# A change to a kernel

A Trainium2 kernel in raw Bass. Each change is traced through the code before it is run; then its result is given, and at the end why.

## The inputs

From the reference program:

~~~python
kernel_name = 'mk_xattn_seq_d1_seqx_r2_51e4e8'
~~~

The reference program's inputs, by name, type and shape:

~~~text
x: float32 [4, 2048, 640]
ctx_768: float32 [4, 154, 384]
L0_xattn_Wq: float32 [640, 640]
L0_xattn_Wk: float32 [384, 640]
L0_xattn_Wv: float32 [384, 640]
L0_xattn_Wq_ca: float32 [4, 640]
L0_xattn_Wk_ca: float32 [384, 640]
L0_xattn_Wv_ca: float32 [384, 640]
L0_xattn_Wout: float32 [640, 640]
L0_xattn_b_out: float32 [640]
~~~

## The kernel

This version passes the check below. Parts that the changes do not touch are left out, as marked.

~~~python
from contextlib import ExitStack
import numpy as np
import concourse.bass as bass
from concourse import mybir
F32 = mybir.dt.float32
F32R = mybir.dt.float32r
ACT = mybir.ActivationFunctionType
ALU = mybir.AluOpType
AX_X = mybir.AxisListType.X
B, S, HID = 4, 2048, 640
HEADS, DH = 8, 80
CAD, TOK, CTX = 384, 4, 154
KEYS = CTX - TOK
SCALE = float(DH) ** -0.5
P = 128
KT = HID // P
CT = CAD // P
CHUNK = 512
CHUNKS = S // CHUNK
ST = CHUNK // P
NST = S // P
VW = DH + 1
REM = KEYS - P
GRP = 4
KR = 120
VT = HEADS * KEYS // KR
VT_HALF = VT // 2
V_HEADS = [sorted({f // KEYS for f in (KR * n, KR * n + KR - 1)}) for n in range(VT_HALF)]
V_ORDER = [0, VT_HALF - 1, 3, 1, 2]
V_SHARED = [n for n in range(VT_HALF) if len(V_HEADS[n]) == 2]
ENC_W = max(KR * n % KEYS for n in range(VT_HALF)) + KR
HT = HEADS * TOK
HALF = HID // 2
BH = B * HT
ROW_OF = np.linspace(0, CAD - 1, S).astype(np.int64)
WIN0 = [int(ROW_OF[CHUNK * i]) for i in range(CHUNKS)]
WIN = max(int(ROW_OF[CHUNK * i + CHUNK - 1]) - WIN0[i] + 1 for i in range(CHUNKS))
TILE_HEADS = [[h for h in range(HEADS) if h * DH < (j + 1) * P and (h + 1) * DH > j * P] for j in range(KT)]
PAIRS = [(j, h) for j in range(KT) for h in TILE_HEADS[j]]
PAIR_AT = {jh: n for n, jh in enumerate(PAIRS)}
BANK_HEADS = [[0, 1, 2], [3, 4, 5], [6, 7]]
def score_runs():
    runs = []
    for bank, heads in enumerate(BANK_HEADS):
        for j in range(KT):
            own = [h for h in TILE_HEADS[j] if h in heads]
            if own:
                runs.append((bank, j, own[0], len(own)))
    return runs
RUNS = score_runs()
SLOTS = S // P
# ... lines 52 to 64 left out
                order.append(("gather", c + 1))
        order += [("o", s, 0), ("o", s, 1)]
    used, copied, use, bank = [0, 0], [0, 0], {}, 1
    for name in order:
        bank = name[2] if name[0] == "o" else 1 - bank
        use[name] = (bank, used[bank], copied[bank])
        used[bank] += 1
        copied[bank] += name[0] != "o"
    return use, used, copied
X_AT = [[0, 1], [2], [3, 4], []]
GATHER_AT = 2
T_USE, T_USED, T_COPIED = turns()
T_HIGH = {}
for _use in T_USE:
    if _use[0] == "q":
        T_HIGH[_use] = len(T_HIGH)
T_HIGHS = len(T_HIGH)
START = 1
GX = CHUNKS * KT
XC_LOADS = 4
XC_AT = [3, 3, 4, 4]
XT_RING = 9
XT_STORES = [sum(m % XT_RING == n for m in range(KT, GX)) for n in range(XT_RING)]
XT_NTH = [sum(k % XT_RING == m % XT_RING for k in range(KT, m + 1)) for m in range(GX)]
Q0_MM = 3 * KT
RUNG = 16
DIFF = TOK - 1
YW = HEADS * DIFF
GYW = YW + TOK
SW = GYW + 1
PHASES, GROUPS = 2, 4
UNITS = CHUNKS * CT * GROUPS
M_BANKS = 3
T_BANK = 2
E_BUFS = 2
UNITS_EARLY = 6
def unit_order():
    early, late = [], []
    for q in range(CHUNKS):
        units = [(ct, r) for ct in range(CT) for r in range(GROUPS)]
        early += [(0, q, ct, r) for ct, r in units]
        n = UNITS_EARLY if q + 2 < CHUNKS else 0
        early += [(1, q, ct, r) for ct, r in units[:n]]
        late += [(1, q, ct, r) for ct, r in units[n:]]
    return early + late, len(early)
UNIT_ORDER, PHASE0_UNITS = unit_order()
AFTER_TURNED, AFTER_PRODUCTS, AFTER_QUERIES = range(3)
TRIPLES = {8: (AFTER_TURNED, AFTER_QUERIES), 9: (AFTER_PRODUCTS,), 10: (AFTER_TURNED,), 11: (AFTER_TURNED,), 12: (AFTER_TURNED,),
           13: (AFTER_TURNED, AFTER_QUERIES), 14: (AFTER_PRODUCTS,), 15: (AFTER_TURNED,), 16: (AFTER_TURNED,), 17: (AFTER_TURNED,),
           18: (AFTER_TURNED, AFTER_QUERIES), 19: (AFTER_PRODUCTS,), 20: (AFTER_TURNED,)}
UNITS_BEFORE_SPLIT = 12
Q0_FILL = [0] * 8 + [4, 4, 3, 2, 2, 3, 3, 3, 3, 3, 3, 3, 3]
Q0_ENDS = (12, 17)
Q0_SPLIT, Q0_TURNED, Q0_TRIPLE = 9, 3, 5
UNITS_STEP = 3
def turned_pieces():
    order = []
    for m in range(GX):
        order.append(("x", m))
        if m > KT and m % KT == 2:
            order.append(("g", m // KT - 1))
    return order + [("g", CHUNKS - 1)]
PIECES = turned_pieces()
E_W = GROUPS * CAD
def constants():
    ident = np.eye(P, dtype=np.float32)
    head_of = np.zeros((P, KT, HEADS), np.float32)
    for j in range(KT):
        for p in range(P):
            head_of[p, j, (j * P + p) // DH] = 1
    block_of = np.zeros((1, 1), np.float32)
    pick = np.zeros((CHUNKS, WIN, CHUNK), np.float32)
    for s in range(S):
        pick[s // CHUNK, ROW_OF[s] - WIN0[s // CHUNK], s % CHUNK] = 1
    rem_of = np.zeros((KR, len(V_SHARED), 2), np.float32)
    for m, n in enumerate(V_SHARED):
        for p in range(KR):
            rem_of[p, m, (KR * n + p) // KEYS - V_HEADS[n][0]] = 1
    last_row = np.zeros((1, 1), np.float32)
    hi_lo = np.eye(2, dtype=np.float32)
    spread = np.zeros((1, 1), np.float32)
    return {"spread": spread, "ident": ident, "head_of": head_of, "block_of": block_of, "pick": pick, "rem_of": rem_of,
            "last_row": last_row, "hi_lo": hi_lo}
class Steps:
    def __init__(self, eng, sem, rounds, per_round):
        self.eng, self.sem, self.base, self.per_round, self.n = eng, sem, rounds * per_round, per_round, 0
    def done(self, instruction):
        instruction.then_inc(self.sem, 1)
        self.n += 1
        self.eng.wait_ge(self.sem, self.base + self.n)
    def close(self):
        assert self.n == self.per_round, (self.n, self.per_round)
def cross_attention(nc, x, ctx, Wq, Wk, Wv, Wq_ca, Wk_ca, Wv_ca, Wout, b_out,
                    c_ident, c_head_of, c_block_of, c_pick, c_rem_of, c_last_row, c_hi_lo, c_spread, out):
    with ExitStack() as stack:
        def sb(name, shape, dt=F32):
            return stack.enter_context(nc.sbuf_tensor(name, shape, dt))
        def sem(name):
            return stack.enter_context(nc.semaphore(name))
        ident = sb("ident", [P, P])
        head_of = sb("head_of", [P, KT, HEADS])
        rem_of = sb("rem_of", [KR, len(V_SHARED), 2])
        hi_lo = sb("hi_lo", [P, 2])
        wq_h, wq_l = sb("wq_h", [P, KT, HID], F32R), sb("wq_l", [P, KT, HID], F32R)
        wo_h, wo_l = sb("wo_h", [P, KT, HID], F32R), sb("wo_l", [P, KT, HID], F32R)
        vw2_b = sb("vw2_b", [3 * HT + 2, HID], F32R)
        vw2_all = nc.dram_tensor("vw2_all", (3, B * HT, HID), F32, kind="Internal").ap()
        gyw_b = sb("gyw_b", [P, len(PAIRS), GYW])
        gyw_all = nc.dram_tensor("gyw_all", (B, P, len(PAIRS) * GYW), F32, kind="Internal").ap()
        xc = sb("xc", [P, 2 * ST, HID])
        xt_h, xt_l = sb("xt_h", [P, KT, CHUNK], F32R), sb("xt_l", [P, KT, CHUNK], F32R)
        xt_raw = xt_l[:, :, :].bitcast(F32)
        xt_all = nc.dram_tensor("xt_all", (B * CHUNKS, P, KT * CHUNK), F32, kind="Internal").ap()
# ... lines 178 to 198 left out
        pick_all = nc.dram_tensor("pick_all", (CHUNKS, WIN, CHUNK), F32, kind="Internal").ap()
# ... lines 200 to 239 left out
        ps_t = stack.enter_context(nc.psum_tensor("ps_t", [P, 2, 512], F32))
        ps_s = stack.enter_context(nc.psum_tensor("ps_s", [P, 3, 512], F32))
        ps_w = stack.enter_context(nc.psum_tensor("ps_w", [P, 3, 512], F32))
        ps_t_flat = ps_t[:, :, :].rearrange("p a b -> p (a b)")
        ps_s_flat = ps_s[:, :, :].rearrange("p a b -> p (a b)")
        ps_w_flat = ps_w[:, :, :].rearrange("p a b -> p (a b)")
        su_small_in, su_misc_in, su_ca_in, su_wq_in, su_wout_in = (
            sem("su_small_in"), sem("su_misc_in"), sem("su_ca_in"), sem("su_wq_in"), sem("su_wout_in"))
# ... lines 248 to 265 left out
        xt_in, xt_high, xt_ready = sem("xt_in"), sem("xt_high"), sem("xt_ready")
        gx_turned, xt_copied, gx_used, y_copied, g_split, gt_full, g_ready = (
            sem("gx_turned"), sem("xt_copied"), sem("gx_used"), sem("y_copied"), sem("g_split"), sem("gt_full"),
            sem("g_ready"))
        max_full, max_free, cst_max, ca_full, ca_ready = (
            sem("max_full"), sem("max_free"), sem("cst_max"), sem("ca_full"), sem("ca_ready"))
        q0_full, q0_high, q0_free = sem("q0_full"), sem("q0_high"), sem("q0_free")
        sc_full, w_ready, w_used, sums_full, ssum_ready, z_full, z_done = (
            sem("sc_full"), sem("w_ready"), sem("w_used"), sem("sums_full"), sem("ssum_ready"), sem("z_full"),
            sem("z_done"))
        s2_ready, e2_ready, p2_ready = sem("s2_ready"), sem("e2_ready"), sem("p2_ready")
        pick_in, pick_out = sem("pick_in"), sem("pick_out")
        vw2_out, vw2_in, t_high = sem("vw2_out"), sem("vw2_in"), sem("t_high")
        t_full, t_free = [sem("t_full0"), sem("t_full1")], [sem("t_free0"), sem("t_free1")]
# ... lines 280 to 286 left out
        KV_LOADS = 5
        block = stack.enter_context(nc.Block())
        def bank_of(use):
            return T_USE[use][0]
        def filled(b, use):
            return b * T_USED[T_USE[use][0]] + T_USE[use][1] + 1
        def before(b, use):
            return START + b * T_COPIED[T_USE[use][0]] + T_USE[use][2]
        def copied(b, use):
            return before(b, use) + 1
        piece_bank = {piece: ps_t[:, n % 2, :] for n, piece in enumerate(PIECES)}
        score_banks = [ps_w[:, 0:2, 0:CAD], ps_t[:, 0:2, 0:CAD]]
        q0_banks = [ps_w[:, 2, :], ps_w[:, 2, :], ps_w[:, 2, :], ps_w[:, 0, :], ps_w[:, 2, :]]
        sums = ps_w[:, 2, 0:CAD]
        z_banks = [ps_s[0:WIN, 0, :], ps_w[0:WIN, 0, :]]
        def gy(bank):
            return ps_w[:, bank, 0:2 * HEADS * GYW].rearrange("p (t h n) -> p t h n", t=2, h=HEADS)
        def v_psum(n):
            wide = 2 * len(V_HEADS[n]) * DH
            bank = {1: ps_w[:, 0, :], 2: ps_w[:, 1, :], 3: ps_s[:, 2, :]}.get(n, ps_t[:, 1, :])
            at = 2 * DH if n == VT_HALF - 1 else 0
            return bank[0:KR, at:at + wide].rearrange("p (r n) -> p r n", r=2)
        def unit(u):
            return (*UNIT_ORDER[u], ps_s[:, u % M_BANKS, :])
        @block.sync
        def _(sp):
# ... lines 313 to 319 left out
            for b in range(B):
                def load_x(i, k):
                    sp.dma_start(xc[:, k * ST:(k + 1) * ST, :],
                                 x_rows[bass.ds(b * CHUNKS + i, 1)].rearrange("a p t n -> p (a t) n")).then_inc(xc_in[k], 16)
# ... lines 324 to 362 left out
                def load_xt(c):
                    sp.dma_start(xt_raw.rearrange("p k s -> p (k s)"),
                                 xt_all[bass.ds(b * CHUNKS + c, 1)].rearrange("a p n -> p (a n)")).then_inc(xt_in, 16)
                def load_pick(c):
                    use = ("gather", c - 1)
                    sp.wait_ge(t_full[bank_of(use)], filled(b, use))
                    sp.dma_start(pick[:, :].bitcast(F32), pick_all[c]).then_inc(pick_in, 16)
                sp.wait_ge(vw2_out, 16 * 3)
                for r in range(3):
                    sp.dma_start(vw2_b[r * HT:(r + 1) * HT, :].bitcast(F32), vw2_all[r, bass.ds(b * HT, HT), :]).then_inc(vw2_in, 16)
                sp.wait_ge(pick_out, 16)
                sp.dma_start(pick[:, :].bitcast(F32), pick_all[0]).then_inc(pick_in, 16)
                for c in range(1, CHUNKS):
                    if c > 1:
# ... lines 377 to 391 left out
        def _(pe):
            def mm(out, lhs, rhs, start, stop):
                return nc.tensor.matmul(out, lhs, rhs, start=start, stop=stop, skip_group_check=True)
            def mm3(out, lhs_h, lhs_l, rhs_h, rhs_l, start, stop):
                mm(out, lhs_h, rhs_h, start, False)
                mm(out, lhs_h, rhs_l, False, False)
                return mm(out, lhs_l, rhs_h, False, stop)
            def turned(out, in_):
                k = in_.shape[0]
                return nc.tensor.transpose(out, in_, ident[0:k, 0:k])
            def turn_wq(dst, j):
                for k in range(KT):
                    last = turned(dst[:, k * P:(k + 1) * P], stage_w[:, k, j * P:(j + 1) * P])
                last.then_inc(wq_turned, 1)
            pe.wait_ge(su_small_in, 16 * (B + 2))
            for c in range(CT):
                turned(ps_s[:, 2, c * B * TOK:(c + 1) * B * TOK], ca_rows[:, c * P:(c + 1) * P])
            for k in range(KT):
                at = CT * B * TOK + k * TOK
                last = turned(ps_s[:, 2, at:at + TOK], wqca_in[:, k * P:(k + 1) * P])
            last.then_inc(su_turned, 1)
            pe.wait_ge(su_turned_ready, 1)
            pe.wait_ge(su_ca_in, 16 * 2)
            for c in range(CT):
                for r, (w, lo, hi) in enumerate(((wk, 0, CAD), (wv, 0, CAD), (wk, CAD, HID), (wv, CAD, HID))):
                    last = mm(ps_w[32 * r:32 * (r + 1), 2, 0:hi - lo], ca_t[:, c, :], w[:, c, lo:hi], c == 0, c == CT - 1)
            last.then_inc(kv2_full, 1)
            pe.wait_ge(su_wq_in, 16)
# ... lines 420 to 423 left out
            for j in range(CT):
                k = P if j + CT < KT else 2 * 32
                last = turned(ps_s[:, 2, j * P:j * P + k], kv2_rows[0:k, j * P:(j + 1) * P])
            last.then_inc(kv2_turned, 1)
            pe.wait_ge(wq_copied, 1)
# ... lines 429 to 433 left out
            for kt in range(KT):
                for j in range(KT):
                    last = mm(ps_s[:, kt // 4, kt % 4 * BH:(kt % 4 + 1) * BH], wq_t[j][:, kt * P:(kt + 1) * P], k2_bd[:, j, :],
                              j == 0 and kt % 4 == 0, j == KT - 1)
            last.then_inc(m2_full, 1)
            pe.wait_ge(su_wout_in, 16)
            pe.wait_ge(v2_ready, 1)
            for half in range(2):
                for j in range(KT):
                    last = mm(ps_t[:, half, 0:HALF], v2_bd[:, j, :], stage_w[:, j, half * HALF:(half + 1) * HALF], j == 0, j == KT - 1)
            last.then_inc(vw2_full, 1)
            pe.wait_ge(vw2_ready, 1)
            def turn_x(k, kt, bank, full):
                for t in range(ST):
                    last = turned(bank[:, t * P:(t + 1) * P], xc[:, k * ST + t, kt * P:(kt + 1) * P])
                last.then_inc(full, 1)
            for b in range(B):
# ... lines 451 to 455 left out
                for c in range(CT):
                    last = turned(ps_w[:, 2, c * TOK:(c + 1) * TOK], ca_rows4[:, c * P:(c + 1) * P])
                last.then_inc(enc_full, 1)
                pe.wait_ge(enc_ready, 2 * (b + 1))
                if b == 0:
                    pe.wait_ge(m2_taken, 1)
                for j in range(KT):
                    for c in range(CT):
                        last = mm(ps_s[:, j // 3, j % 3 * KEYS:(j % 3 + 1) * KEYS], wk[:, c, j * P:(j + 1) * P],
                                  enc_t[:, c, 0:KEYS], c == 0, c == CT - 1)
                last.then_inc(k_full, 1)
                pe.wait_ge(cst_base, b + 1)
                for a in range(PHASES):
                    for c in range(CT):
                        last = turned(ps_w[:, a, c * P:(c + 1) * P], cst[:, c, a, :])
                    last.then_inc(ca_base_full, 1)
                for n in V_ORDER:
                    if n == 1:
                        pe.wait_ge(ca_base_ready, PHASES * (b + 1))
                    at, lo, hi = KR * n % KEYS, V_HEADS[n][0] * DH, (V_HEADS[n][-1] + 1) * DH
                    for c in range(CT):
                        last = mm(v_psum(n), enc_t[:, c, at:at + KR], wv[:, c, :].rearrange("p (r n) -> p r n", r=2)[:, :, lo:hi],
                                  c == 0 and n < VT_HALF - 1, c == CT - 1)
                    last.then_inc(v_full, 1)
                def products(i, kt):
                    pe.wait_ge(xt_copied, b * GX + i * KT + kt + 1)
                    if kt == 0 and i == 0:
                        pe.wait_ge(vals_ready, VT_HALF * (b + 1))
                        if b:
                            pe.wait_ge(gyw_in, 16 * b)
                        else:
                            pe.wait_ge(gyw_first, 1)
                    if kt == 0 and i:
                        pe.wait_ge(y_copied, (b * CHUNKS + i) * 2)
                    h0, hs, n0 = TILE_HEADS[kt][0], len(TILE_HEADS[kt]), PAIR_AT[(kt, TILE_HEADS[kt][0])]
                    for t in range(ST):
                        at = t % 2 * HEADS * GYW + h0 * GYW
                        last = mm(ps_w[:, t // 2, at:at + hs * GYW], xt[:, (i * KT + kt) % XT_RING, t * P:(t + 1) * P],
                                  gyw_b[:, n0:n0 + hs, :].rearrange("p n k -> p (n k)"), kt == 0 and t % 2 == 0, kt == KT - 1)
                    last.then_inc(gx_used, 1)
                def piece_free(piece):
                    n = PIECES.index(piece)
                    if n >= 2:
                        kind, old = PIECES[n - 2]
                        if kind == "x":
                            pe.wait_ge(xt_copied, b * GX + old + 1)
                        else:
                            pe.wait_ge(g_ready, b * CHUNKS + old + 1)
                def turn_g(i):
                    pe.wait_ge(g_split, b * CHUNKS + i + 1)
                    piece_free(("g", i))
                    for t in range(ST):
                        last = turned(piece_bank[("g", i)][:, t * P:(t + 1) * P], gst[:, t, :, :].rearrange("p h k -> p (h k)"))
                    last.then_inc(gt_full, 1)
                def max_unit(u):
                    phase, q, ct, r, bank = unit(u)
                    if u >= M_BANKS:
                        pe.wait_ge(max_free, b * PHASES * UNITS + u - M_BANKS + 1)
                    else:
                        pe.wait_ge(keys_ready, b + 1)
                    if phase == 0 and ct == 0 and r == 0:
                        pe.wait_ge(g_ready, b * CHUNKS + q + 1)
                    if u % M_BANKS == T_BANK and PHASE0_UNITS <= u < PHASE0_UNITS + M_BANKS:
                        pe.wait_ge(ca_ready, b * PHASES + 1)
                    rows = slice(32 * r, 32 * r + RUNG * phase + 3 * TOK)
                    mm(bank, ca_mat[rows, phase, ct * P:(ct + 1) * P], g[rows, q * CHUNK:(q + 1) * CHUNK], True,
                       True).then_inc(max_full, 1)
                def max_units(first, n):
                    for u in range(first, first + n):
                        max_unit(u)
                def queries0(n, count):
                    for n in range(n, min(n + count, KT * Q0_MM)):
                        j, r = divmod(n, Q0_MM)
                        kt, part = divmod(r, 3)
                        if r == 0 and j > 2:
                            pe.wait_ge(y_copied, 2 * CHUNKS * (b + 1) + j - KT + 1)
                        elif r == 0 and j:
                            pe.wait_ge(q0_free, b * KT + j)
                        if j == 0 and part == 0:
                            pe.wait_ge(xt_ready, b * CHUNKS * KT + kt + 1)
                        cols = slice(j * P, (j + 1) * P)
                        last = mm(q0_banks[j], (wq_h, wq_h, wq_l)[part][:, kt, cols], (xt_h, xt_l, xt_h)[part][:, kt, :],
                                  r == 0, r == Q0_MM - 1)
                        if r == Q0_MM - 1:
                            last.then_inc(q0_full, 1)
                done, first = 0, 0
                for m in range(GX + 1):
                    if m < GX:
                        i, kt = divmod(m, KT)
                        if kt == 0:
                            pe.wait_ge(xc_in[i % 2], 16 * (b * XC_LOADS + i // 2 + 1))
                        if m == 1:
                            pe.wait_ge(vals_ready, VT_HALF * b + 2)
                        piece_free(("x", m))
                        turn_x(i % 2, kt, piece_bank[("x", m)], gx_turned)
                    def triple(place):
                        nonlocal first
                        if place in TRIPLES.get(m, ()):
                            max_units(first, M_BANKS)
                            first += M_BANKS
                    if m in Q0_ENDS:
                        queries0(done, Q0_FILL[m])
                    triple(AFTER_TURNED)
                    if m >= 1:
                        i, kt = divmod(m - 1, KT)
                        products(i, kt)
                        if i and kt == 1:
                            turn_g(i - 1)
                    triple(AFTER_PRODUCTS)
                    if m not in Q0_ENDS:
                        queries0(done, Q0_FILL[m])
                    done += Q0_FILL[m]
                    triple(AFTER_QUERIES)
                queries0(done, Q0_SPLIT)
                turn_g(CHUNKS - 1)
                done += Q0_SPLIT
                queries0(done, Q0_TURNED)
                done += Q0_TURNED
                for u in range(first, PHASE0_UNITS, M_BANKS):
                    max_units(u, M_BANKS)
                    if u + M_BANKS < PHASE0_UNITS:
                        queries0(done, Q0_TRIPLE)
                        done += Q0_TRIPLE
                def turn_ca(a):
                    pe.wait_ge(cst_max, b * PHASES + a + 1)
                    for c in range(CT):
                        last = turned(ps_s[:, T_BANK, c * P:(c + 1) * P], cst[:, c, a, :])
                    last.then_inc(ca_full, 1)
                def scores(a, st):
                    if st == 0:
                        pe.wait_ge(ca_ready, b * PHASES + a + 1)
                        if a == 0:
                            pe.wait_ge(q0_free, b * KT + 4)
                            pe.wait_ge(g_ready, CHUNKS * (b + 1))
                    for p in range(2):
                        k = (a * NST + st) * 2 + p
                        if k >= 2:
                            pe.wait_ge(w_ready, b * PHASES * NST * 2 + k - 1)
                        for r in (2 * p, 2 * p + 1):
                            rows = slice(32 * r, 32 * r + 32)
                            last = mm(score_banks[p][:, r % 2, :], g[rows, st * P:(st + 1) * P], ca_mat[rows, a, :], True, True)
                        last.then_inc(sc_full, 1)
                def weigh(a, st):
                    n = a * NST + st
                    pe.wait_ge(w_ready, b * PHASES * NST * 2 + n * 2 + 2)
                    if st == 0 and a == 0:
                        pe.wait_ge(y_ones, 2 * (b + 1))
                        pe.wait_ge(q0_free, (b + 1) * KT)
                    if st == 0 and a:
                        pe.wait_ge(ssum_ready, b * PHASES + a)
                    for j in range(GROUPS):
                        last = mm(ps_w[32 * j:32 * (j + 1), 2, 0:CAD], y_all[:, st, 2 * j + a, :], e_buf[n % E_BUFS][:, j, :],
                                  st == 0, st == NST - 1)
                    last.then_inc(w_used, 1)
                def turn_z(a):
                    pe.wait_ge(ssum_ready, b * PHASES + a + 1)
                    if a == 0:
                        pe.wait_ge(p_ready, b * SLOTS + 1)
                    if a:
                        pe.wait_ge(w_ready, (b + 1) * PHASES * NST * 2)
                    for w in range(CHUNKS):
                        last = turned(z_banks[a][:, w * P:(w + 1) * P], ssum[:, WIN0[w]:WIN0[w] + WIN])
                    last.then_inc(z_full, 1)
                tile0, chunk0 = b * SLOTS, b * CHUNKS
                def queries(c):
                    pe.wait_ge(ot_low, tile0 + c * ST - 1)
                    for j in range(KT):
# ... lines 623 to 629 left out
                        for kt in range(KT):
                            if j == 0:
                                pe.wait_ge(xt_ready, (chunk0 + c) * KT + kt + 1)
                            last = mm3(ps_t[:, bank_of(use), :], wq_h[:, kt, cols], wq_l[:, kt, cols], xt_h[:, kt, :],
                                       xt_l[:, kt, :], kt == 0, kt == KT - 1)
                        last.then_inc(t_full[bank_of(use)], 1)
                def gather(c):
                    use = ("gather", c)
                    pe.wait_ge(pick_in, 16 * (chunk0 + c + 1))
                    pe.wait_ge(p2_ready, b + 1)
                    pe.wait_ge(t_free[bank_of(use)], before(b, use))
                    mm(ps_t[0:3 * HT, bank_of(use), :], p2_parts[:, c, :, :].rearrange("p r n -> p (r n)"), pick[:, :], True,
                       True).then_inc(t_full[bank_of(use)], 1)
                def tile_scores(s, banks=(0, 1, 2)):
                    c, t = divmod(s, ST)
# ... lines 645 to 649 left out
                    for bank, j, h0, hs in RUNS:
# ... lines 651 to 660 left out
                        rows = slice(t * P, (t + 1) * P)
                        last = mm3(ps_s[:, bank, c0:c0 + hs * KEYS], qt_h[:, j, rows], qt_l[:, j, rows],
                                   keys_h[:, at:at + hs, :].rearrange("p h k -> p (h k)"),
                                   keys_l[:, at:at + hs, :].rearrange("p h k -> p (h k)"), bank != seen, True)
                        seen = bank
                    if banks[-1] == 2:
                        last.then_inc(s_full, 1)
                def turn_weights(s, parts):
# ... lines 669 to 672 left out
                    for part in parts:
                        use = ("p", s, part)
                        bank = bank_of(use)
                        pe.wait_ge(t_free[bank], before(b, use))
                        for n in range(GRP * part, min(GRP * (part + 1), VT)):
                            q = n - GRP * part
                            last = turned(ps_t[0:KR, bank, q * P:(q + 1) * P], probs[:, KR * n:KR * (n + 1)])
                        last.then_inc(t_full[bank], 1)
                def values(s):
                    banks = (2, 0)
                    for n in range(VT):
                        r, m = divmod(n, VT_HALF)
                        if n % GRP == 0:
                            use = ("p", s, n // GRP)
                            pe.wait_ge(t_free[bank_of(use)], copied(b, use))
                        if n == VT_HALF:
                            pe.wait_ge(ya_ready, START + tile0 + s)
                            if s == 0:
                                pe.wait_ge(z_done, PHASES * (b + 1))
                        h0, hs = V_HEADS[m][0], len(V_HEADS[m])
                        last = mm(ps_w[:, banks[r], h0 * VW:(h0 + hs) * VW], probs_t[0:KR, n, :],
                                  v_all[:, r, m, 0:hs, :].rearrange("p i v -> p (i v)"), m == 0, m == VT_HALF - 1)
                        if m == VT_HALF - 1:
                            last.then_inc(ov_full, 1)
                def turn_o(s):
                    pe.wait_ge(on_ready, tile0 + s + 1)
                    for bank in range(2):
                        pe.wait_ge(t_free[bank], before(b, ("o", s, bank)))
                    for j in range(KT):
                        last = turned(ps_t_flat[:, j * P:(j + 1) * P], o_norm[:, j * P:(j + 1) * P])
                        if j in (3, 4):
                            last.then_inc(t_full[j - 3], 1)
                def project(s, half, kts=range(KT)):
                    c, t = divmod(s, ST)
                    if kts[0]:
                        pass
                    elif half == 0:
                        pe.wait_ge(ot_low, tile0 + s + 1)
                    else:
                        pe.wait_ge(y_ready, START + tile0 + s)
                    cols = slice(half * HALF, (half + 1) * HALF)
                    for kt in kts:
                        rows = slice(kt * P, (kt + 1) * P)
                        mm3(ps_w[:, half, 0:HALF], ot_h[:, s % 2, rows], ot_l[:, s % 2, rows], wo_h[:, kt, cols],
                            wo_l[:, kt, cols], kt == 0, False)
                    if kts[-1] == KT - 1:
                        if half == 0 and t == 0:
                            pe.wait_ge(t_free[bank_of(("gather", c))], copied(b, ("gather", c)))
                        mm(ps_w[:, half, 0:HALF], p2_rows[:, c % 2, t * P:(t + 1) * P], vw2_b[:, cols], False,
                           True).then_inc(y_full, 1)
                queries0(done, 2 * Q0_TRIPLE)
                turn_ca(0)
                queries0(done + 2 * Q0_TRIPLE, KT * Q0_MM)
                max_units(PHASE0_UNITS, 2)
                scores(0, 0)
                first = PHASE0_UNITS + 2
                for st in range(NST):
                    if st + 1 < NST:
                        scores(0, st + 1)
                    units = min(UNITS_STEP, PHASES * UNITS - first)
                    max_units(first, units)
                    first += units
                    weigh(0, st)
                    if st == 12:
                        tile_scores(0, (0,))
                    if st == 13:
                        turn_ca(1)
                        tile_scores(0, (1,))
                scores(1, 0)
                tile_scores(0, (2,))
                for st in range(NST):
                    if st + 1 < NST:
                        scores(1, st + 1)
                    weigh(1, st)
                    if st == 10:
                        turn_z(0)
                tile_scores(1, (0,))
                turn_z(1)
                tile_scores(1, (1, 2))
                pe.wait_ge(vw2_in, 16 * 3 * (b + 1))
                pe.wait_ge(wo_ready, 1)
                for s in range(SLOTS):
                    c, t = divmod(s, ST)
                    if s and s + 1 < SLOTS:
                        if t == ST - 1:
                            queries(c + 1)
                        if s > 1:
                            tile_scores(s + 1)
                    turn_weights(s, (0, 1))
                    if s == 1:
                        gather(0)
                    if s:
                        project(s - 1, 0)
                    turn_weights(s, (2,))
                    if c + 1 < CHUNKS and t == GATHER_AT:
                        gather(c + 1)
                    values(s)
                    if s == 0:
                        tile_scores(2, (0,))
                        turn_o(0)
                        tile_scores(2, (1, 2))
                    if s:
                        project(s - 1, 1, range(0, 2))
                    if s:
                        turn_o(s)
                    if s:
                        project(s - 1, 1, range(2, KT))
                project(SLOTS - 1, 0)
                project(SLOTS - 1, 1)
        @block.scalar
        def _(act):
            copy, exp = ACT.Copy, ACT.Exp
            for dst, src in (
                (head_of[:, :, :], c_head_of),
                (rem_of[:, :], c_rem_of),
                (hi_lo[3 * HT:3 * HT + 2, :], c_hi_lo),
                (bias_in[0:1, :], b_out.rearrange("(a n) -> a n", a=1)),
                (bias_in[1:2, :], b_out.rearrange("(a n) -> a n", a=1)),
            ):
                act.dma_start(dst, src).then_inc(su_misc_in, 16)
            act.dma_start(pick_all, c_pick).then_inc(pick_out, 16)
            for j, src in enumerate((ps_t_flat, ps_s_flat, ps_w_flat, ps_t_flat, ps_s_flat)):
                act.wait_ge(wq_turned, j + 1)
                nc.scalar.activation(wq_t[j], src[:, 0:HID], copy).then_inc(wq_copied, 1)
            for b in range(B):
                act.wait_ge(enc_full, b + 1)
                enc_psum = ps_t[:, 0, 0:CT * KEYS].rearrange("p (c k) -> p c k", c=CT)
                nc.scalar.activation(enc_t[:, :, 0:KEYS], enc_psum, copy).then_inc(enc_ready, 1)
                nc.scalar.activation(enc_t[:, :, KEYS:ENC_W], enc_psum[:, :, 0:ENC_W - KEYS], copy).then_inc(enc_ready, 1)
                for a in range(PHASES):
                    act.wait_ge(ca_base_full, b * PHASES + a + 1)
                    nc.scalar.activation(ca_mat[:, a, :], ps_w[:, a, 0:CAD], copy).then_inc(ca_base_ready, 1)
                for m, n in enumerate(V_ORDER):
                    act.wait_ge(v_full, VT_HALF * b + max(m + 1, 2))
                    for i in range(len(V_HEADS[n])):
                        last = nc.scalar.activation(v_all[:, :, n, i, 0:DH], v_psum(n)[:, :, i * DH:(i + 1) * DH], copy,
                                                    scale=rem_of[:, V_SHARED.index(n), i:i + 1] if n in V_SHARED else 1.0)
                    last.then_inc(vals_ready, 1)
                def copy_x(m):
                    i, kt = divmod(m, KT)
                    act.wait_ge(gx_turned, b * GX + m + 1)
                    slot = m % XT_RING
                    if m >= XT_RING:
                        old = m - XT_RING
                        act.wait_ge(gx_used, b * GX + old + 1)
                        if old < KT:
                            act.wait_ge(xt_ready, b * CHUNKS * KT + old + 1)
                        else:
                            act.wait_ge(xt_stored[slot], 16 * (b * XT_STORES[slot] + XT_NTH[old]))
                    nc.scalar.activation(xt[:, slot, :], piece_bank[("x", m)], copy).then_inc(xt_copied, 1)
                def copy_y(i):
                    act.wait_ge(gx_used, b * GX + (i + 1) * KT)
                    for bank in range(2):
                        st = i * ST + 2 * bank
                        nc.scalar.activation(y_all[:, st:st + 2, :, 0:GYW], gy(bank), copy).then_inc(y_copied, 1)
                def copy_g(i):
                    act.wait_ge(gt_full, b * CHUNKS + i + 1)
                    nc.scalar.activation(g[:, i * CHUNK:(i + 1) * CHUNK], piece_bank[("g", i)], copy).then_inc(g_ready, 1)
                def q0_highs(j):
                    act.wait_ge(q0_full, b * KT + j + 1)
                    nc.scalar.activation(qt_h[:, j, :], q0_banks[j], copy).then_inc(q0_high, 1)
                for k in range(2):
                    act.wait_ge(stored[k], START + 16 * b * (SLOTS // 2))
                if b == 0:
                    act.wait_ge(vw2_out, 16 * 3)
                for m in range(GX):
                    i, kt = divmod(m, KT)
                    copy_x(m)
                    if 1 <= m <= KT:
                        act.wait_ge(xt_copied, b * GX + m)
                        nc.scalar.activation(xt_h[:, m - 1, :], xt[:, m - 1, :], copy).then_inc(xt_high, 1)
                    if i and kt == 0:
                        copy_y(i - 1)
                    if i > 1 and kt == 2:
                        q0_highs(i - 2)
                    if i and kt == 2:
                        copy_g(i - 1)
                copy_y(CHUNKS - 1)
                q0_highs(2)
                copy_g(CHUNKS - 1)
# ... lines 853 to 858 left out
                def high(dst, use):
                    act.wait_ge(t_full[bank_of(use)], filled(b, use))
                    nc.scalar.activation(dst, ps_t[:, bank_of(use), :], copy).then_inc(t_high, 1)
                def x_high(c, kt):
                    act.wait_ge(xt_in, 16 * (b * (CHUNKS - 1) + c))
                    nc.scalar.activation(xt_h[:, kt, :], xt_raw[:, kt, :], copy).then_inc(xt_high, 1)
                def turned_weights(dst, src, use):
                    act.wait_ge(t_full[bank_of(use)], filled(b, use))
                    nc.scalar.activation(dst, src, copy).then_inc(t_free[bank_of(use)], 1)
                def remaining_weights(s):
                    use = ("p", s, 2)
                    turned_weights(probs_t[0:KR, 2 * GRP:VT, :],
                                   ps_t[0:KR, bank_of(use), 0:(VT - 2 * GRP) * P].rearrange("p (r s) -> p r s", s=P), use)
                def weight(s, h):
                    bank, c = h // 3, h % 3
                    return nc.scalar.activation(probs[:, h * KEYS:(h + 1) * KEYS], ps_s[:, bank, c * KEYS:(c + 1) * KEYS], exp,
                                                bias=neg_max[:, s % 2, h:h + 1], scale=SCALE)
                def weights(s):
                    use = ("p", s - 1, 1)
                    act.wait_ge(t_full[bank_of(use)], filled(b, use))
                    if s == 1:
                        remaining_weights(s - 1)
                    act.wait_ge(nmax_ready, tile0 + s + 1)
                    for h in range(HEADS):
                        if s > 1 and (h + 1) * KEYS > 2 * GRP * KR >= h * KEYS:
                            remaining_weights(s - 1)
                        last = weight(s, h)
                    last.then_inc(p_ready, 1)
                def store(s):
                    act.wait_ge(y_ready, START + tile0 + s + 1)
                    act.dma_start(out_rows[bass.ds(tile0 + s, 1)].rearrange("a p n -> p (a n)"),
                                  o_tile[:, s % 2, :]).then_inc(stored[s % 2], 16)
# ... lines 891 to 940 left out
        def _(pool):
            for b in range(B):
                pool.wait_ge(v_full, VT_HALF * (b + 1))
                nc.gpsimd.memset(y_all[:, :, :, GYW:SW], 1.0).then_inc(y_ones, 1)
                nc.gpsimd.memset(y_all[:, :, :, SW:SW + 3], 0.0).then_inc(y_ones, 1)
        @block.vector
        def _(dve):
# ... lines 948 to 960 left out
            n = CT * B * TOK
            v.tensor_copy(ca_t[:, :, 0:B * TOK], ps_s[:, 2, 0:n].rearrange("p (k n) -> p k n", k=CT))
            v.tensor_copy(wqca_t, ps_s[:, 2, n:n + KT * TOK].rearrange("p (k n) -> p k n", k=KT)).then_inc(su_turned_ready, 1)
            dve.wait_ge(kv2_full, 1)
            v.tensor_copy(kv2_rows[0:64, :], ps_w[0:64, 2, 0:CAD])
            v.tensor_copy(kv2_rows[64:P, 0:HID - CAD], ps_w[64:P, 2, 0:HID - CAD]).then_inc(kv2_copied, 1)
            dve.wait_ge(su_wq_in, 16)
            steps.done(v.tensor_copy(wq_h[:, :, :], stage_w))
            v.tensor_tensor(wq_l[:, :, :], stage_w, wq_h[:, :, :], ALU.subtract).then_inc(wq_ready, 1)
            dve.wait_ge(kv2_turned, 1)
            dve.wait_ge(su_misc_in, 16 * 5)
            for a, (dst, full) in enumerate(((k2_bd, kv2_ready), (v2_bd, v2_ready))):
                for j in range(KT):
                    at = j % CT * P + 32 * (a + 2 * (j // CT))
                    mask = head_of[:, j, :].unsqueeze(1).unsqueeze(3).broadcast_to([P, B, HEADS, TOK])
                    src = ps_s[:, 2, at:at + B * TOK].rearrange("p (b t) -> p b t", b=B).unsqueeze(2).broadcast_to([P, B, HEADS, TOK])
                    last = v.tensor_tensor(dst[:, j, :].rearrange("p (b h t) -> p b h t", b=B, h=HEADS), src, mask, ALU.mult)
                last.then_inc(full, 1)
# ... lines 979 to 987 left out
            by_token = lambda a: a.rearrange("p (n t) -> p n t", t=TOK)
            m2_from = ((ps_s[:, 0, :], 0, 4 * BH), (ps_s[:, 1, 0:BH], 4 * BH, KT * BH))
            for src, lo, hi in m2_from:
                last = v.tensor_copy(m2_full_sb[:, lo:hi], src)
# ... lines 992 to 1017 left out
            for b in range(B):
                dve.wait_ge(enc_full, b + 1)
                steps = Steps(dve, dve_ca, b, 2)
                ca_cols = ps_w[:, 2, 0:CT * TOK].rearrange("p (c t) -> p c t", c=CT)
                steps.done(v.tensor_copy(ca_hl[:, 0, :, :].bitcast(F32R), ca_cols))
                steps.done(v.tensor_tensor(ca_hl[:, 1, :, :].bitcast(F32R), ca_cols, ca_hl[:, 0, :, :], ALU.subtract))
# ... lines 1024 to 1032 left out
                def k_psum(j):
                    return ps_s[:, j // 3, j % 3 * KEYS:(j % 3 + 1) * KEYS]
                for m in range(len(PAIRS) + 1):
                    if m < len(PAIRS):
# ... lines 1037 to 1045 left out
                def split_g(i):
                    dve.wait_ge(y_copied, (b * CHUNKS + i + 1) * 2)
                    if i:
                        dve.wait_ge(gt_full, b * CHUNKS + i)
                    st = i * ST
                    raw = y_all[:, st:st + ST, :, YW:GYW]
                    v.tensor_copy(gst[:, :, :, TOK:2 * TOK].bitcast(F32R), raw)
                    splits.done(v.tensor_copy(gst[:, :, :, 0:TOK].bitcast(F32R), raw))
                    v.tensor_tensor(gst[:, :, :, 2 * TOK:3 * TOK].bitcast(F32R), raw, gst[:, :, :, 0:TOK],
                                    ALU.subtract).then_inc(g_split, 1)
                def unit_maxima(first, n):
                    for u in range(first, first + n):
                        a, q, ct, r, bank = unit(u)
                        dve.wait_ge(max_full, b * PHASES * UNITS + u + 1)
                        n = ct * GROUPS + r
                        v.tensor_reduce(unit_max[:, a, n, q:q + 1], bank, AX_X, ALU.max).then_inc(max_free, 1)
                maxima = Steps(dve, dve_max, b, 2 * PHASES)
                def place_maxima(a):
                    dve.wait_ge(max_free, b * PHASES * UNITS + (PHASE0_UNITS, PHASES * UNITS)[a])
                    maxima.done(v.tensor_reduce(row_max[:, :, :].rearrange("p c r -> p (c r)"), unit_max[:, a, :, :], AX_X, ALU.max))
                    at = RUNG * a + 3 * TOK
                    high, low = by_rung[:, :, a, :, at], by_rung[:, :, a, :, at + 1]
                    maxima.done(v.tensor_scalar(high.bitcast(F32R), row_max[:, :, :], -1.0, None, ALU.mult))
                    v.scalar_tensor_tensor(low.bitcast(F32R), row_max[:, :, :], -1.0, high, ALU.mult, ALU.subtract).then_inc(cst_max, 1)
                def take_ca(a):
                    dve.wait_ge(ca_full, b * PHASES + a + 1)
                    v.tensor_copy(ca_mat[:, a, :], ps_s[:, T_BANK, 0:CAD]).then_inc(ca_ready, 1)
                def q0_lows(j):
                    dve.wait_ge(q0_high, b * KT + j + 1)
                    v.tensor_tensor(qt_l[:, j, :], q0_banks[j], qt_h[:, j, :], ALU.subtract).then_inc(q0_free, 1)
                per_chunk = CT * GROUPS
                for kt in range(KT):
                    dve.wait_ge(xt_high, b * CHUNKS * KT + kt + 1)
                    v.tensor_tensor(xt_l[:, kt, :], xt[:, kt, :], xt_h[:, kt, :], ALU.subtract).then_inc(xt_ready, 1)
                split_g(0)
                first = 0
# ... lines 1082 to 1102 left out
                def maximum(s):
                    dve.wait_ge(s_full, tile0 + s + 1)
                    v.tensor_reduce(neg_max[:, s % 2, 0:6].rearrange("p (a h) -> p a h", a=2),
                                    ps_s[:, 0:2, 0:3 * KEYS].rearrange("p a (h k) -> p a h k", h=3), AX_X, ALU.max)
                    steps.done(v.tensor_reduce(neg_max[:, s % 2, 6:8], ps_s[:, 2, 0:2 * KEYS].rearrange("p (h k) -> p h k", h=2),
                                               AX_X, ALU.max))
                    v.tensor_scalar(neg_max[:, s % 2, :], neg_max[:, s % 2, :], -SCALE, None, ALU.mult).then_inc(nmax_ready, 1)
                maximum(0)
                zs = Steps(dve, dve_z, b, 4)
                def head_means(a):
                    dve.wait_ge(z_full, b * PHASES + a + 1)
                    z = z_banks[a].rearrange("p (n k) -> p n k", k=32)
                    zs.done(v.reciprocal(z_rec[:, :], z[:, :, GYW]))
                    v.tensor_tensor(z_norm[:, :, :], z[:, :, 0:YW],
                                    z_rec[:, :].unsqueeze(2).broadcast_to([WIN, CHUNKS * GROUPS, YW]), ALU.mult).then_inc(z_done, 1)
                    dve.wait_ge(z_done, b * PHASES + a + 1)
                    zs.done(v.tensor_reduce(s2_diff[:, a, :, :], z_norm[:, :, :].rearrange("p (w j) k -> p w k j", j=GROUPS),
                                            AX_X, ALU.add))
                head_means(0)
                def low(dst, high_part, use):
                    dve.wait_ge(t_high, b * T_HIGHS + T_HIGH[use] + 1)
                    v.tensor_tensor(dst, ps_t[:, bank_of(use), :], high_part, ALU.subtract).then_inc(t_free[bank_of(use)], 1)
                def x_low(c, kt):
                    dve.wait_ge(xt_high, (b * CHUNKS + c) * KT + kt + 1)
                    v.tensor_tensor(xt_l[:, kt, :], xt_raw[:, kt, :], xt_h[:, kt, :], ALU.subtract).then_inc(xt_ready, 1)
                head_means(1)
                zs.close()
                def picked(c):
                    use = ("gather", c)
                    dve.wait_ge(t_full[bank_of(use)], filled(b, use))
                    v.tensor_copy(p2_rows[0:3 * HT, c % 2, :],
                                  ps_t[0:3 * HT, bank_of(use), :]).then_inc(t_free[bank_of(use)], 1)
                def turned_weights(s):
                    use = ("p", s, 1)
                    dve.wait_ge(t_full[bank_of(use)], filled(b, use))
                    v.tensor_copy(probs_t[0:KR, GRP:2 * GRP, :],
                                  ps_t[0:KR, bank_of(use), :].rearrange("p (r s) -> p r s", r=GRP)).then_inc(t_free[bank_of(use)], 1)
                def normalise(s):
                    for r in range(2):
                        dve.wait_ge(ov_full, (tile0 + s) * 2 + r + 1)
                        o = ps_w[:, 2 if r == 0 else 0, 0:GRP * VW].rearrange("p (q v) -> p q v", q=GRP)
                        steps.done(v.reciprocal(o_rec[:, r * GRP:(r + 1) * GRP], o[:, :, DH]))
                        last = v.tensor_tensor(o_norm[:, r * HALF:(r + 1) * HALF].rearrange("p (q d) -> p q d", q=GRP),
                                               o[:, :, 0:DH],
                                               o_rec[:, r * GRP:(r + 1) * GRP].unsqueeze(2).broadcast_to([P, GRP, DH]), ALU.mult)
                    last.then_inc(on_ready, 1)
                def add_rows(s, half):
                    c, t = divmod(s, ST)
                    if half == 0:
                        dve.wait_ge(stored[s % 2], START + 16 * (b * (SLOTS // 2) + s // 2))
                        if t == 0:
                            dve.wait_ge(xc_in[c % 2], 16 * (b * XC_LOADS + XC_AT[c]))
                    dve.wait_ge(y_full, (tile0 + s) * 2 + half + 1)
                    cols = slice(half * HALF, (half + 1) * HALF)
                    v.tensor_tensor(o_tile[:, s % 2, cols], ps_w[:, half, 0:HALF], xc[:, c % 2 * ST + t, cols],
                                    ALU.add).then_inc((ya_ready, y_ready)[half], 1)
                maximum(1)
# ... lines 1160 to 1208 left out
_INS = ["x", "ctx_768", "L0_xattn_Wq", "L0_xattn_Wk", "L0_xattn_Wv", "L0_xattn_Wq_ca", "L0_xattn_Wk_ca",
        "L0_xattn_Wv_ca", "L0_xattn_Wout", "L0_xattn_b_out"]
_CONSTS = ["ident", "head_of", "block_of", "pick", "rem_of", "last_row", "hi_lo", "spread"]
def kernel(**inputs):
# ... lines 1213 to 1217 left out
    for name, a in [(n, inputs[n]) for n in _INS] + [(n, consts[n]) for n in _CONSTS]:
        a = np.ascontiguousarray(a)
        arrays[f"in_{name}_dram"] = a
        args.append(nc.dram_tensor(f"in_{name}_dram", a.shape, mybir.dt.from_np(a.dtype), kind="ExternalInput").ap())
    out = nc.dram_tensor("out_dram", (B, S, HID), F32, kind="ExternalOutput").ap()
# ... lines 1223 to 1226 left out
~~~

## The check

Each version is built for the chip and then run in the instruction-level simulator with its race detector on. The run must end, and the outputs must be finite and agree with the reference within bounds. A version can fail by a data race, a semaphore race, a deadlock, NaN or inf, wrong values, a read of memory that it has not written, or a refusal by the build. The simulator fills memory that was never written with NaN and refuses most reads of bytes that still belong to an earlier tile.

## Change 1, to the kernel above

~~~diff
--- before.py
+++ after.py
@@ -117,6 +117,7 @@
 Q0_ENDS = (12, 17)
 Q0_SPLIT, Q0_TURNED, Q0_TRIPLE = 9, 3, 5
 UNITS_STEP = 3
+UNREAD = 4
 def turned_pieces():
     order = []
     for m in range(GX):
@@ -527,10 +528,10 @@
                     for n in range(n, min(n + count, KT * Q0_MM)):
                         j, r = divmod(n, Q0_MM)
                         kt, part = divmod(r, 3)
-                        if r == 0 and j > 2:
-                            pe.wait_ge(y_copied, 2 * CHUNKS * (b + 1) + j - KT + 1)
+                        if r == 0 and j == 3:
+                            pe.wait_ge(y_copied, 2 * CHUNKS * (b + 1) - 1)
                         elif r == 0 and j:
-                            pe.wait_ge(q0_free, b * KT + j)
+                            pe.wait_ge(q0_free, b * KT + min(j, 3))
                         if j == 0 and part == 0:
                             pe.wait_ge(xt_ready, b * CHUNKS * KT + kt + 1)
                         cols = slice(j * P, (j + 1) * P)
@@ -725,6 +726,8 @@
                 queries0(done + 2 * Q0_TRIPLE, KT * Q0_MM)
                 max_units(PHASE0_UNITS, 2)
                 scores(0, 0)
+                for n in range(UNREAD):
+                    mm(ps_s[:, T_BANK, :], wq_h[:, n, 0:P], xt_h[:, n, :], True, True)
                 first = PHASE0_UNITS + 2
                 for st in range(NST):
                     if st + 1 < NST:
@@ -790,10 +793,10 @@
                 (bias_in[1:2, :], b_out.rearrange("(a n) -> a n", a=1)),
             ):
                 act.dma_start(dst, src).then_inc(su_misc_in, 16)
-            act.dma_start(pick_all, c_pick).then_inc(pick_out, 16)
             for j, src in enumerate((ps_t_flat, ps_s_flat, ps_w_flat, ps_t_flat, ps_s_flat)):
                 act.wait_ge(wq_turned, j + 1)
                 nc.scalar.activation(wq_t[j], src[:, 0:HID], copy).then_inc(wq_copied, 1)
+            act.dma_start(pick_all, c_pick).then_inc(pick_out, 16)
             for b in range(B):
                 act.wait_ge(enc_full, b + 1)
                 enc_psum = ps_t[:, 0, 0:CT * KEYS].rearrange("p (c k) -> p c k", c=CT)
~~~

### Trace

1. The hunks, in order.
 - `UNREAD = 4` is a new constant.
 - `queries0` changes its waits: j=3 takes `y_copied` with `- 1`, and j=4 takes `q0_free, b * KT + min(j, 3)`. This touches ps_w banks 0 and 2.
 - After `scores(0, 0)`, four matmuls write `ps_s[:, T_BANK, :]` from `wq_h[:, n, 0:P]` and `xt_h[:, n, :]`.
 - The `pick_all` DMA on the ACT queue moves behind the five `wq_t` copies. It touches semaphore `pick_out`.

2. Wait values in `queries0`, with KT=5 and CHUNKS=4. For j=3 the old value is 8(b+1)+3-5+1 = 8(b+1)-1, the same as the new one. For j=1 and j=2, min(j,3)=j, so nothing changes. Only j=4 changes, from `y_copied` ≥ 8(b+1) to `q0_free` ≥ 5b+3: at b=0, 8 becomes 3; at b=3, 32 becomes 18.

3. Is bank ps_w 2 free for j=4? `q0_banks` gives bank 2 to j=0, 1, 2 and 4, and bank 0 to j=3. The previous user of bank 2 is j=2. Its readers are `q0_highs(2)` and `q0_lows(2)`, and the latter waits `q0_high` ≥ 5b+3 and raises `q0_free` to 5b+3. The new wait covers both readers exactly.

4. Was the removed `y_copied` wait protecting something else? The gy reads are in ps_w banks 0 and 1. j=3 needs bank 0, and 8(b+1)-1 is the first of the two increments of `copy_y(3)`, which is bank 0. Bank 1 is next written by `scores(0, 0)`. Before that, PE passes `turn_g(3)`, which waits `g_split` ≥ 4(b+1), and `split_g(3)` waits `y_copied` ≥ 8(b+1). j=4 begins at n=60. The fills total 39, then 9 takes them to 48, and `turn_g(CHUNKS - 1)` comes there, ahead of n=60. The full count is therefore already known at j=4.

5. Can the new j=4 wait deadlock? n=60 falls in the second `queries0(done, Q0_TRIPLE)` (56..60), after units 48..53 have been issued. The DVE call order of `q0_lows(2)` is left out. If it stood behind a unit of 54 or more, PE would stall for ever. In the passing version, however, j=4's overwrite of bank 2 had only `y_copied` as its own wait, and ACT calls `q0_highs(2)` after `copy_y(CHUNKS - 1)`. The order against `q0_lows(2)` therefore had to come from another wait already met, such as `max_free` for unit 50 at unit 53. That makes `q0_lows(2)` reachable without any later PE work, so no cycle follows.

6. Added matmuls: is ps_s bank 2 free? `turn_ca(0)` wrote it and `take_ca(0)` reads it, then raises `ca_ready`. `scores(0, 0)` waits `ca_ready` ≥ 2b+1 just before the new lines, so that read is complete. Units 60 and 61 use banks 0 and 1, so the DVE reductions then running are in other banks.

7. Does the rubbish reach anyone? The next user of bank 2 is unit 62 (62%3=2), with start True and N=512 over all 128 output partitions. By the Trainium skill's PSUM page, `first_mm` clears the bits and overwrites. Matmuls complete in program order, and the dummies span all row groups, including unit 62's. No reader waits on anything between them.

8. Operand legality: K=128, M=128, N=512, both F32R, and an fp32 output of exactly 2 KiB in one bank. `wq_h` and `xt_h` indices 0..3 are below KT. Both were read by `queries0`, after `xt_ready` for kt 0..4, so they are written.

9. Who overwrites `xt_h` next? `x_high(1, kt)` does, gated by `xt_in`. The SP wait ahead of `load_xt` is partly left out, and might only cover the end of `queries0`. `load_xt` itself writes `xt_l`, which the dummies do not read. On ACT, `x_high` is defined after the left-out lines 853 to 858, and the phase exponentials would sit in the left-out lines 891 to 940, ahead of its calls. Those need `sc_full` from later scores, and these follow the dummies on PE. That order is likely but not printed, as is any aliasing of `xt_h`. No printed line shows a race.

10. Moved DMA. Its printed consumer is SP, `sp.wait_ge(pick_out, 16)`, followed by the load of `pick_all[0]`. Could ACT block before issuing it? It now waits `wq_turned` 1..5, produced by PE's `turn_wq`, and PE's printed setup waits are on input loads and on ACT/DVE copies, none on `pick_out`. SP's wait comes after `vw2_out`, itself late in setup. The count stays one increment of 16, and later `load_pick` calls follow that wait on SP. This closes.

11. No fault was found. The riskiest access is the extra read of `xt_h` and write of ps_s bank 2. The write is closed by `pe.wait_ge(ca_ready, b * PHASES + a + 1)`, while the read rests partly on the left-out ACT order. The forecast is that the version passes, with a race on `xt_h` as the main residual risk.

Verdict before the run: it passes the check (chance of passing: 86 in 100).

### Result

The version passed the check. It also gave the right result on a Trainium2 chip.

## Why change 1 passed

A near version failed with a data race:

~~~text
PsumBankConflict: PSUM bank conflict (core 0): PE WRITE(ps_w) and the earlier DVE READ(ps_w) both use PSUM bank 7, partitions 0-31, and nothing orders them: the earlier instruction is DVE instruction #169 and engine PE is only synchronized with DVE instructions through #168.
Prior Instruction I-14542 : DVE TensorTensor wait:S[q0_high]>=5 out=[dt.float32r@qt_l_set+2048:[[2560, 128], [1, 512]]] in=[dt.float32@ps_w_set+1024:[[1536, 128], [1, 512]], dt.float32r@qt_h_set+2048:[[2560, 128], [1, 512]]] op=AluOpType.subtract  update:S[q0_free]++1
[cut]
~~~

From that version to this one:

~~~diff
--- before.py
+++ after.py
@@ -529,8 +529,8 @@
                         j, r = divmod(n, Q0_MM)
                         kt, part = divmod(r, 3)
-                        if r == 0 and j > 2:
-                            pe.wait_ge(y_copied, 2 * CHUNKS * (b + 1) + j - KT + 1)
+                        if r == 0 and j == 3:
+                            pe.wait_ge(y_copied, 2 * CHUNKS * (b + 1) - 1)
                         elif r == 0 and j:
-                            pe.wait_ge(q0_free, b * KT + j)
+                            pe.wait_ge(q0_free, b * KT + min(j, 3))
                         if j == 0 and part == 0:
                             pe.wait_ge(xt_ready, b * CHUNKS * KT + kt + 1)
@@ -728,5 +728,5 @@
                 scores(0, 0)
                 for n in range(UNREAD):
-                    mm(ps_w[:, 2, :], wq_h[:, n, 0:P], xt_h[:, n, :], True, True)
+                    mm(ps_s[:, T_BANK, :], wq_h[:, n, 0:P], xt_h[:, n, :], True, True)
                 first = PHASE0_UNITS + 2
                 for st in range(NST):
~~~

The place most easily broken is the four added matmuls, whose full 2 KiB output takes over a PSUM bank between two users. In `ps_s[:, T_BANK, :]` the last reader is `take_ca(0)`, which raises `ca_ready`. `scores(0, 0)`, just ahead on PE, holds `pe.wait_ge(ca_ready, b * PHASES + a + 1)`. Units 60 and 61 use `ps_s` banks 0 and 1. Unit 62 starts its own group in bank 2, and nothing reads the dummies.

The near version sent them to `ps_w[:, 2, :]`, bank 7 after two `ps_t`, three `ps_s` and two `ps_w` banks. The message names the earlier access: a DVE subtract waiting `q0_high` >= 5 and writing `qt_l_set+2048`, which is `q0_lows(4)` at b = 0. `scores(0, 0)` waits only `q0_free` >= b*KT + 4, so the fifth read is unordered. The full count, `pe.wait_ge(q0_free, (b + 1) * KT)`, stands in `weigh(0, 0)`, after the dummies. In the kernel before the change, that wait protects the bank.

The deciding rule is in the message and the Trainium skill's PSUM page: a PE write and a DVE read of one bank and quadrant must be ordered.

The changed j = 4 wait also holds: `q0_free` >= 5b + 3 covers `q0_lows(2)`, the last reader before j = 4 fills bank 2.

The trace in hindsight. The forecast was right. Step 6 decided it: the `ca_ready` wait in `scores(0, 0)` covers the last read of `ps_s` bank 2. Steps 2 to 4 correctly recount the j = 4 wait, with fills of 39, then 48, and n = 60 after `turn_g(CHUNKS - 1)`. 

Step 5 rested on the left-out DVE order of `q0_lows(2)` and argued from the passing version. The completed run settles that no deadlock follows. Step 9 left the next overwrite of `xt_h` open on left-out ACT and SP lines; the pass under the race detector shows it ordered there, and the chip result was right. Step 10 depended partly on left-out setup lines; the run shows that the later `pick_all` DMA does not block SP for ever.

To carry over. When extra matmuls are added between users of a PSUM bank, compare the semaphore count already waited on PE with the last reader of that exact bank; a wait one count short, such as `q0_free` at 4 of 5, leaves that reader unordered unless another wait already met covers it.
